# A change to a kernel

A Trainium2 kernel in raw Bass. Each change is traced through the code before it is run; then its result is given, and at the end why.

## The inputs

From the reference program:

~~~python
kernel_name = 'mk_audio_tower_d1_tok_audfeat512_r4_aff45f'
~~~

The reference program's inputs, by name, type and shape:

~~~text
x: float32 [32, 256, 64]
L0_tok_W: float32 [128, 320]
L0_tok_b: float32 [128]
L0_tok_gamma: float32 [128]
L0_tok_beta: float32 [128]
L0_attn_qkv_w: float32 [128, 384]
L0_attn_qkv_b: float32 [384]
L0_attn_rpb: float32 [16, 25]
L0_attn_proj_w: float32 [128, 128]
L0_attn_proj_b: float32 [128]
L0_ffn_Wg: float32 [128, 8]
L0_ffn_bg: float32 [8]
L0_ffn_W1: float32 [8, 128, 512]
L0_ffn_b1: float32 [8, 512]
L0_ffn_W2: float32 [8, 512, 128]
L0_ffn_b2: float32 [8, 128]
~~~

## The kernel

This version passes the check below. Parts that the changes do not touch are left out, as marked.

~~~python
import concourse.bass as bass
from concourse import mybir
from concourse.alu_op_type import AluOpType as ALU
from contextlib import ExitStack
F32 = mybir.dt.float32
F16 = mybir.dt.float16
I32 = mybir.dt.int32
ACT = mybir.ActivationFunctionType
AX = mybir.AxisListType
B, S, D = 32, 256, 64
TAPS = 5
L = S - TAPS + 1
C = 128
# ... lines 14 to 17 left out
NE, FF = 8, 512
FC = FF // C
# ... lines 20 to 22 left out
CT = CB * L
NC = B // CB
TT = 126
TPC = CT // TT
NT = NC * TPC
SUB = 63
NG = CT // SUB
# ... lines 30 to 35 left out
TOP = 2
BLK = 384
SPT = BLK // 128
NB = (TOP * NTOK + NE * (BLK - 1)) // BLK
REGION = NTOK + BLK
# ... lines 41 to 44 left out
XSCALE = 64.0
WSCALE = 64.0
# ... lines 47 to 53 left out
ALONE = NC - 4
GATED = [(c, c + 1) for c in range(0, ALONE, 2)] + [(c,) for c in range(ALONE, NC)]
# ... lines 56 to 61 stand in the diff
TILE_BUF = [c % 4 if c < 8 else c % 2 for c in range(NC)]
UNDER_PV = KS
POOL_ADDS = {c: (0, 1) for c in range(NC)} | {NC - 2: (0,), NC - 1: ()}
# ... lines 65 to 79 stand in the diff
        row *= n
    return bass.AP(tensor=t[:].tensor, offset=offset + part0 * row, ap=[[row, parts], *[list(d) for d in dims]])
def tower(nc, x, tok_W, tok_b, tok_gamma, tok_beta, qkv_w, qkv_b, rpb, proj_w, proj_b,
          Wg, bg, W1, b1, W2, b2, out):
    ctx = ExitStack()
    with ctx:
        def sb(name, shape, dt=F32):
            return ctx.enter_context(nc.sbuf_tensor(name, shape, dt))
        def sem(name):
            return ctx.enter_context(nc.semaphore(name))
        ident = sb("ident", [128, 128])
# ... lines 91 to 102 left out
        wg_sb = sb("wg_sb", [C, NE])
# ... lines 104 to 111 left out
        before = sb("before", [TT, TT], F16)
        ones16 = sb("ones16", [TT, TT], F16)
# ... lines 114 to 150 left out
        gxT = sb("gxT", [C, CT])
# ... lines 152 to 161 left out
        xrow = [[sb(f"xrow{j}_{i}", [TT, TPC, ROW]) for i in range(3)] +
                [view(pool_mem, TT, 4 * FF + j * TPC * ROW, [ROW, TPC], [1, ROW])] for j in range(TOP)]
        lg = sb("lg", [TT, GTILES, NE])
# ... lines 165 to 173 left out
        counted = sb("counted", [TT, NGR + 1, NE], F16)
        fresh = sb("fresh", [TT, NE], F16)
        weight = sb("weight", [TT, TOP, NT])
        tb_id = sb("tb_id", [SEGS, NB])
        tb_upto = sb("tb_upto", [SEGS, SEGS])
        tb_expert = sb("tb_expert", [1, SEGS])
        tb_m = sb("tb_m", [SEGS, 2])
# ... lines 181 to 198 stand in the diff
        halves1 = view(qk[1], C, 0, [1, NW // 2]).bitcast(F16)
        w1_hi, w1_lo, w2_hi, w2_lo = (h.rearrange("c (e f) -> c e f", e=NE) for h in (
            halves0[:, 0:NW], halves0[:, NW:2 * NW], halves0[:, 2 * NW:3 * NW], halves1))
        xb = [view(pool_mem, 128, i * SPT * ROW, [ROW, SPT], [1, ROW]) for i in range(4)]
        xh, xl = ([view(t, C, i * BLK // 2, [1, BLK // 2]).bitcast(F16) for i in range(2)] for t in (q_copy, xnT[0]))
        FB = FC * BLK
        act32 = [view(chan, C, i * FB, [1, FB]) for i in range(2)]
        act_hi = [view(chan, C, 2 * FB + i * FB, [1, FB // 2]).bitcast(F16) for i in range(2)]
        act_lo = [view(chan, C, 2 * FB + i * FB + FB // 2, [1, FB // 2]).bitcast(F16) for i in range(2)]
# ... lines 208 to 213 left out
        banks = ctx.enter_context(nc.psum_tensor("banks", [128, 8 * 512], F32))
        bank = [banks[:, 512 * i:512 * i + 512] for i in range(8)]
# ... lines 216 to 251 left out
        s_v = sem("s_v")
# ... lines 253 to 256 left out
        s_sc = sem("s_sc")
# ... lines 258 to 262 left out
        s_pv = sem("s_pv")
# ... lines 264 to 266 left out
        s_res = sem("s_res")
# ... lines 268 to 280 left out
        s_gxT = sem("s_gxT")
        s_lg = sem("s_lg")
        s_lgb = sem("s_lgb")
        s_rank = sem("s_rank")
        s_slot = sem("s_slot")
        s_scat = [sem(f"s_scat{i}") for i in range(4)]
# ... lines 287 to 293 stand in the diff
        s_wld = [sem(f"s_wld{i}") for i in range(WBUF)]
# ... lines 295 to 298 left out
        s_whalves = sem("s_whalves")
        s_xb = [sem(f"s_xb{i}") for i in range(4)]
        s_row = [sem(f"s_row{i}") for i in range(2)]
        s_xbT = sem("s_xbT")
        s_xh = sem("s_xh")
        s_xl = sem("s_xl")
        s_ids = sem("s_ids")
        s_h = sem("s_h")
        s_gelu = sem("s_gelu")
        s_hi32 = sem("s_hi32")
        s_act_hi = sem("s_act_hi")
        s_split = sem("s_split")
        s_y = sem("s_y")
        s_ev = sem("s_ev")
# ... lines 313 to 320 left out
        def wait(eng, semaphore, value):
            if isinstance(value, int) and value <= 0:
                return
            eng.wait_ge(semaphore, value)
# ... lines 325 to 334 left out
        def wait_alone(eng, semaphore, value):
            wait(eng, semaphore, value)
            if not isinstance(value, int):
                eng.sem_inc(s_passed, 1)
# ... lines 339 to 363 left out
        def chan_cols(c):
            return chan[:, bass.ds(c * CT, CT)]
        x_flat = x.rearrange("b s d -> (b s) d")
# ... lines 367 to 377 stand in the diff
        ADDS = len(STEPS)
        SUMS = (0, 1, 8, 9, 12)
        SMS = 5
# ... lines 381 to 384 left out
        def _(sp):
# ... lines 386 to 443 left out
            sp.dma_start(halves0[:, :].rearrange("c (h n) -> c h n", h=3),
                         w_halves[0:3].rearrange("h c e f -> c h (e f)")).then_inc(s_whalves, 16)
            sp.dma_start(halves1[:, :], w_halves[3].rearrange("c e f -> c (e f)")).then_inc(s_whalves, 16)
            sp.wait_ge(s_gconst, N_GCONST)
# ... lines 448 to 469 stand in the diff
                                 ).then_inc(s_xb[n % 4], 16)
            def fetch(c):
                u, n = c % 4, min(NEEDED[c], NB)
# ... lines 473 to 499 left out
        def _(pool):
# ... lines 501 to 590 left out
            def attention(c, par, inside):
# ... lines 592 to 595 left out
                if inside(-3) and c - 3 < ALONE:
# ... lines 597 to 603 stand in the diff
# ... lines 604 to 621 left out
        def _(pe):
# ... lines 623 to 720 left out
            def spread(c, between):
# ... lines 722 to 740 left out
                pe.wait_ge(s_sc, SMS * c + SMS)
                for g in range(NG):
                    if g > 1:
# ... lines 744 to 778 stand in the diff
                nc.tensor.matmul(t, ones16[:, :], counted[:, i, :], start=True, stop=False)
                for a in range(TPC):
                    ins = nc.tensor.matmul(t, ones16[:, :], chosen[:, a, :], start=False, stop=(a == TPC - 1))
# ... lines 782 to 792 stand in the diff
                        pe.wait_ge(s_add_dve, added_by_dve(c, b))
                    for t in range(2 * b, 2 * b + 2):
                        dst = bank[6][0:TT, C * t:C * t + C]
                        for j in SUMS:
                            nc.tensor.matmul(dst, pv[:, CT * j + TT * t:CT * j + TT * t + TT], proj_sb[:, :],
# ... lines 798 to 827 stand in the diff
                    nc.tensor.matmul(r[:, t:n, :], ones16[:, :], chosen[:, 0:n - t, :], start=False, stop=False)
# ... lines 829 to 844 stand in the diff
                    spread(c, between)
                else:
                    for g in range(NG):
# ... lines 848 to 857 stand in the diff
# ... lines 858 to 879 left out
# ... lines 880 to 929 stand in the diff
                    inner(b, u % 2, held["inner"])
                if inside(-1):
# ... lines 932 to 942 stand in the diff
            act.wait_ge(s_wT, 1)
            nc.scalar.activation(w_tap[:, 0:2, :].rearrange("p a o -> p (a o)"), bank[7][:, 0:256], ACT.Copy,
                                 scale=WSCALE)
# ... lines 946 to 1018 left out
            def deviations_again(g):
# ... lines 1020 to 1022 left out
                nc.scalar.activation(grstd[g % 2][:, :], gln[:, :], ACT.Exp, scale=-0.5).then_inc(s_grstd, 1)
            def token_rows(g):
# ... lines 1025 to 1030 stand in the diff
                    if j == 0:
# ... lines 1032 to 1035 left out
                ins.then_inc(s_rows, 1)
# ... lines 1037 to 1043 stand in the diff
                nc.scalar.copy(xnT[n % 2][:, :], bank[0][:, 0:CT]).then_inc(s_xnT, 1)
# ... lines 1045 to 1064 left out
            def keep_values(n):
# ... lines 1066 to 1071 stand in the diff
                nc.scalar.activation(pr[:, 0:n, :], lg[:, 0:n, :], ACT.Exp).then_inc(s_gexp, 1)
            def attention(c, par, inside):
# ... lines 1074 to 1078 left out
                if inside(3) and c + 3 > 1:
# ... lines 1080 to 1086 stand in the diff
                if c - 1 in ENDS_WITH:
# ... lines 1088 to 1146 left out
            over_chunks(attention)
# ... lines 1148 to 1158 stand in the diff
                    e = nc.scalar.value_load(tab_e[0:1, bass.ds(b, 1)], min_val=0, max_val=NE - 1)
                    wait(act, s_split, FC * (b - 1))
# ... lines 1161 to 1189 left out
        def _(dve):
# ... lines 1191 to 1215 left out
            for n in range(HALF):
                V.tensor_copy(bias[0:32, 0:HALF - n, n], rel_bias[0:32, KS + HALF:KS + 2 * HALF - n]
# ... lines 1218 to 1223 stand in the diff
            dve.wait_ge(s_bias_half, 2 * HALF + 2)
            V.tensor_tensor(bias_lo[:, :, :], bias[:, :, :], bias_hi[:, :, :], ALU.subtract).then_inc(s_bias_half, 1)
# ... lines 1226 to 1337 left out
                return view(t, TT, 0, [1, n], [0, NE])
# ... lines 1339 to 1345 stand in the diff
                dve.wait_ge(s_lgb, GATED[i][-1] + 1)
                V.tensor_reduce(gm[:, 0:n], lg[:, 0:n, :], AX.X, ALU.max).then_inc(s_g, 1)
# ... lines 1348 to 1374 left out
            def second_pick(group, i):
# ... lines 1376 to 1386 left out
                elif i == 4:
                    ins = V.tensor_tensor(h, ranks_of(n), per_tile(gm, n), ALU.is_equal)
                elif i == 5:
                    ins = V.tensor_tensor(chosen[:, 0:n, :], hot[:, 0, 0:n, :], h, ALU.add)
                else:
                    ins = V.tensor_tensor(weight[:, 1, t0:t0 + n], gs[:, 0:n], weight[:, 0, t0:t0 + n], ALU.mult)
                ins.then_inc(s_g, 1)
            def slot_step(group, i):
                n = tiles_of(group)
# ... lines 1396 to 1402 stand in the diff
                    V.tensor_tensor(hit[:, :, 0:n, :].rearrange("p j t e -> p j (t e)"),
                                    hot[:, :, 0:n, :].rearrange("p j t e -> p j (t e)"),
                                    view(slot, TT, 0, [0, TOP], [1, n * NE]), ALU.mult).then_inc(s_slot, 1)
# ... lines 1406 to 1416 left out
                elif i == 5:
# ... lines 1418 to 1420 left out
                    V.tensor_copy(idx[group % 4][:, :, 0:n], pos[:, :, 0:n]).then_inc(s_slot, 1)
            n = [0]
            def step(ins):
# ... lines 1424 to 1483 stand in the diff
                        dve.wait_ge(s_lnst, NC)
                        variances(1, rest)
                    if c == 0 and g == 6:
# ... lines 1487 to 1507 stand in the diff
                if inside(-1):
# ... lines 1509 to 1513 left out
                if gated is not None:
                    gate_sum(gated)
                    gate_reciprocal(gated)
# ... lines 1517 to 1526 stand in the diff
# ... lines 1527 to 1539 left out
                if gated is not None and c != NC - 1:
                    for i in range(7):
# ... lines 1542 to 1547 stand in the diff
# ... lines 1548 to 1567 left out
            def result_rows(b, buf):
                if b >= 4:
# ... lines 1570 to 1579 stand in the diff
                                None, ALU.mult).then_inc(s_hi32, 1)
# ... lines 1581 to 1595 left out
            def experts(b, u, inside):
# ... lines 1597 to 1601 left out
                if inside(0):
                    result_rows(b, u % 4)
                    for (c, j), at in ADDED_AT.items():
                        if at == b:
                            add_result(c, j)
# ... lines 1607 to 1613 stand in the diff
                    upper(b, u % 2, 3)
# ... lines 1615 to 1627 stand in the diff
                first, second = (comb[c % 4][:, j, :].rearrange("p (t c) -> p t c", t=TPC) for j in range(TOP))
                rows = tile_rows(tokens, c)
                done = LATE[0] + 2 * i
# ... lines 1631 to 1656 left out
~~~

## The check

Each version is built for the chip and then run in the instruction-level simulator with its race detector on. The run must end, and the outputs must be finite and agree with the reference within bounds. A version can fail by a data race, a semaphore race, a deadlock, NaN or inf, wrong values, a read of memory that it has not written, or a refusal by the build. The simulator fills memory that was never written with NaN and refuses most reads of bytes that still belong to an earlier tile. The race detector takes semaphore waits and drains, with what follows from them, as order. Queue order serves between TensorE's matmuls and transposes, except in the row-tile case below; on another engine it does not order a compute instruction's write after an earlier compute instruction's read, whatever the distance. It also counts as data races, when nothing orders them, two engines on one PSUM bank and 32-partition quadrant, reads included; two matmuls from different row tiles of one tiling mode into one bank and quadrant; and two Pool instructions in which different Q7 cores both read or both write the same 16 partitions, the cores being counted from each operand's start partition. A wait on an engine's compute instruction covers its earlier compute instructions. Most reads of SBUF or PSUM bytes last written under another tensor's name are refused, padding included.

## Change 1, to the kernel above

~~~diff
--- before.py
+++ after.py
@@ -56,6 +56,9 @@
 GATE_OF = {c: i for i, cs in enumerate(GATED) for c in cs}
 ENDS_WITH = {cs[-1]: i for i, cs in enumerate(GATED)}
 GTILES = 2 * TPC
+GT_BANK = [5 if g == NC - 1 else 0 for g in range(NC)]
+LG_BANK = [5 if g >= NC - 2 else 0 for g in range(NC)]
+RANK_BANK = [{NC - 2: 7, NC - 1: 6}.get(cs[0], 3) for cs in GATED]
 Q_BANK = {n: 5 if n == 1 else 1 for n in range(NC)}
 V_BANK = {n: 4 if n < 2 else 1 for n in range(NC)}
 TILE_BANK = [4 + c % 4 if c < 8 else 6 + c % 2 for c in range(NC)]
@@ -65,15 +68,16 @@
 NGR = len(GATED)
 SEGS = NGR * NE
 EARLY = 8
-KNOWN = GATE_OF[NC - 3] + 1
-LEVELS = (NC - 5, NC - 4, NC - 3)
-NEEDED = [(TOP * CT * (GATED[GATE_OF[c]][-1] + 1) + NE * (BLK - 1)) // BLK for c in range(NC)]
+KNOWN = GATE_OF[ALONE - 1] + 1
+SENT_KNOWN, SENT_ALL = 1, 2
+NEEDED = [max((TOP * CT * (GATED[GATE_OF[c]][-1] + 1) + NE * (BLK - 1)) // BLK, EARLY + NE) for c in range(NC)]
 FETCH_AT = [n + 6 + c % 2 for c, n in enumerate(NEEDED)]
 STORE_AT = [FETCH_AT[c] + 5 + c % 2 for c in range(NC)]
 LATE = [c for c in range(NC) if STORE_AT[c] > NB + 2]
 SCALED_AT = {(c, j): FETCH_AT[c] - 1 + c % 2 + j for c in range(NC) if c not in LATE for j in range(TOP)}
 ADDED_AT = {cj: at + 1 for cj, at in SCALED_AT.items()}
 ROUND_UP = 2.0 ** 23
+ROUND_SIGNED = 1.5 * 2.0 ** 23
 def view(t, parts, offset, *dims, part0=0):
     row = 1
     for n in t.shape[1:]:
@@ -181,18 +185,18 @@
         tb_new = sb("tb_new", [SEGS, 1])
         tb_end = sb("tb_end", [SEGS, 1])
         tb_start = sb("tb_start", [SEGS, 1])
-        tb_vals = sb("tb_vals", [SEGS, 6])
-        tb_counts = sb("tb_counts", [TT, len(LEVELS), KNOWN * NE], F16)
-        tb_full = sb("tb_full", [SEGS, len(LEVELS)])
-        tb_late = sb("tb_late", [1, len(LEVELS), EARLY])
-        tb_need = sb("tb_need", [1, EARLY])
+        tb_vals = sb("tb_vals", [SEGS, 3])
+        tb_each = sb("tb_each", [KNOWN * NE, NE])
+        tb_same = sb("tb_same", [KNOWN * NE, SEGS])
+        tb_taken = sb("tb_taken", [KNOWN * NE, 1])
+        tb_gone = sb("tb_gone", [SEGS, 1])
         tb_has = sb("tb_has", [SEGS, NB])
         tb_e = sb("tb_e", [1, NB])
         tb_u = sb("tb_u", [1, NB])
         tab_e = sb("tab_e", [1, NB], I32)
-        tab_row = sb("tab_row", [1, NB, 2], I32)
+        tab_row = sb("tab_row", [1, NB], I32)
         gelu_table = sb("gelu_table", [1, 1])
-        first_row = [sb(f"first_row{i}", [1, 2], I32) for i in range(2)]
+        first_row = [sb(f"first_row{i}", [1, 1], I32) for i in range(2)]
         tab_pad = sb("tab_pad", [1, NE], I32)
         NW = NE * FF
         halves0 = view(qk[0], C, 0, [1, 3 * NW // 2]).bitcast(F16)
@@ -287,7 +291,7 @@
         s_total = sem("s_total")
         s_table = sem("s_table")
         s_tab_pad = sem("s_tab_pad")
-        s_tb_counts = sem("s_tb_counts")
+        s_same = sem("s_same")
         s_level = sem("s_level")
         s_pads = sem("s_pads")
         s_pad_last = sem("s_pad_last")
@@ -367,11 +371,14 @@
         out_flat = out.rearrange("b t c -> (b t) c")
         N_PAR = 5
         N_GCONST = 25
-        EARLY_NEW, EARLY_HAS, TABLE_EARLY = 8, 14, 22
-        REST_NEW, REST_HAS, TABLE = 5, 10, 22 + 15
-        RANKS = 320
+        EARLY_NEW, EARLY_HAS, TABLE_EARLY = 5, 10, 16
+        REST_NEW, REST_HAS, TABLE = 6, 12, 16 + 17
+        EARLY_AT, EARLY_ROWS = 448, 456
+        RANKS = 448
         GS = 15
         SLS = 6
+        def X_BANK(b):
+            return 2 if b == 0 else 4
         ROUTES = 16 * TOP * TPC
         ACT_HI = (1, 2)
         STEPS = ((0, 4, 4), (8, 10, 2), (0, 2, 2))
@@ -448,22 +455,19 @@
             sp.dma_start(slots[NE * REGION:NE * REGION + BLK, :].rearrange("(k p) c -> p k c", p=128), pad[:, :, :]
                          ).then_inc(s_pad_last, 16)
             sp.wait_ge(s_table, TABLE_EARLY)
+            sp.wait_ge(s_level, SENT_KNOWN)
             def load_block(b, u, inside):
                 if inside(3):
                     n = b + 3
                     if n == EARLY:
                         sp.wait_ge(s_table, TABLE)
-                    width = 2 if n < EARLY else 1
-                    sp.dma_start(first_row[n % 2][:, 0:width], tab_row[0:1, n, 0:width]).then_inc(s_row[n % 2], 16)
+                    sp.dma_start(first_row[n % 2][:, :], tab_row[0:1, n:n + 1]).then_inc(s_row[n % 2], 16)
                 if inside(2):
                     n = b + 2
                     sp.wait_ge(s_row[n % 2], 16 * (n // 2) + 16)
                     row = nc.sync.value_load(first_row[n % 2][0:1, 0:1], min_val=0, max_val=NE * REGION)
-                    if n < EARLY:
-                        level = nc.sync.value_load(first_row[n % 2][0:1, 1:2], min_val=1, max_val=len(LEVELS) + 1)
-                        wait_alone(sp, s_level, level)
-                    elif n == EARLY:
-                        sp.wait_ge(s_level, len(LEVELS) + 1)
+                    if n == EARLY:
+                        sp.wait_ge(s_level, SENT_ALL)
                     wait(sp, s_xbT, n - 3)
                     wait(sp, s_ids, n - 3)
                     sp.dma_start(xb[n % 4][:, :, :], slots[bass.ds(row, BLK), :].rearrange("(k p) c -> p k c", p=128)
@@ -597,7 +601,7 @@
                     send(c - 3)
                 if inside(-2) and c - 2 >= ALONE:
                     send(c - 2)
-                    if c - 3 in LEVELS:
+                    if c - 3 == ALONE - 1:
                         landed(c - 3)
             for i in range(NC):
                 split_weight(i)
@@ -744,35 +748,49 @@
                         upper_half(g)
                     half(g, p_lo, False).then_inc(s_px, 1)
                     between(g)
-            def table_counts(groups):
-                n = NE * groups
-                pe.wait_ge(s_slot, SLS * groups)
-                if groups == KNOWN:
-                    pe.wait_ge(s_tb_counts, 1)
-                else:
-                    pe.wait_ge(s_table, TABLE_EARLY)
-                    pe.wait_ge(s_tab_pad, 1)
+            def early_counts():
+                n = NE * KNOWN
+                pe.wait_ge(s_slot, SLS * KNOWN)
+                pe.wait_ge(s_v, NC)
                 for col, upto in enumerate((1, 0)):
-                    nc.tensor.matmul(bank[7][0:n, col:col + 1],
-                                     counted[:, upto:upto + groups, :].rearrange("p i e -> p (i e)"), ones16[:, 0:1],
+                    nc.tensor.matmul(bank[1][0:n, EARLY_AT + col:EARLY_AT + col + 1],
+                                     counted[:, upto:upto + KNOWN, :].rearrange("p i e -> p (i e)"), ones16[:, 0:1],
                                      start=True, stop=True)
-                if groups == KNOWN:
-                    for i in range(len(LEVELS)):
-                        nc.tensor.matmul(bank[7][0:n, 4 + i:5 + i], tb_counts[:, i, :], ones16[:, 0:1], start=True, stop=True)
-                nc.tensor.matmul(bank[7][0:n, 2:3], tb_expert[:, 0:n], ident[0:1, 0:1], start=True, stop=True
+                nc.tensor.matmul(bank[1][0:n, EARLY_AT + 2:EARLY_AT + 3], tb_expert[:, 0:n], ident[0:1, 0:1],
+                                 start=True, stop=True).then_inc(s_total, 1)
+            def early_ends():
+                n = NE * KNOWN
+                pe.wait_ge(s_table, EARLY_NEW)
+                nc.tensor.matmul(bank[1][0:n, EARLY_AT + 3:EARLY_AT + 4], tb_upto[0:n, 0:n], tb_new[0:n, :],
+                                 start=True, stop=True).then_inc(s_total, 1)
+            def early_rows():
+                n = NE * KNOWN
+                pe.wait_ge(s_table, EARLY_HAS)
+                for j in range(2):
+                    ins = nc.tensor.matmul(bank[1][0:1, EARLY_ROWS + EARLY * j:EARLY_ROWS + EARLY * j + EARLY],
+                                           tb_vals[0:n, j:j + 1], tb_has[0:n, 0:EARLY], start=True, stop=True)
+                ins.then_inc(s_total, 1)
+            def rest_counts():
+                pe.wait_ge(s_slot, SLS * NGR)
+                pe.wait_ge(s_table, TABLE_EARLY)
+                pe.wait_ge(s_same, 2)
+                pe.wait_ge(s_tab_pad, 1)
+                for col, upto in enumerate((1, 0)):
+                    nc.tensor.matmul(bank[7][0:SEGS, col:col + 1],
+                                     counted[:, upto:upto + NGR, :].rearrange("p i e -> p (i e)"), ones16[:, 0:1],
+                                     start=True, stop=True)
+                nc.tensor.matmul(bank[7][0:SEGS, 4:5], tb_same[:, :], tb_taken[:, :], start=True, stop=True)
+                nc.tensor.matmul(bank[7][0:SEGS, 2:3], tb_expert[:, :], ident[0:1, 0:1], start=True, stop=True
                                  ).then_inc(s_total, 1)
-            def table_ends(groups, done):
-                n = NE * groups
-                pe.wait_ge(s_table, done)
-                nc.tensor.matmul(bank[7][0:n, 3:4], tb_upto[0:n, 0:n], tb_new[0:n, :], start=True, stop=True
+            def rest_ends():
+                pe.wait_ge(s_table, TABLE_EARLY + REST_NEW)
+                nc.tensor.matmul(bank[7][0:SEGS, 3:4], tb_upto[:, :], tb_new[:, :], start=True, stop=True
                                  ).then_inc(s_total, 1)
-            def table_rows(groups, done):
-                n = NE * groups
-                lo, hi = (0, EARLY) if groups == KNOWN else (EARLY, NB)
-                pe.wait_ge(s_table, done)
-                for j in range(6 if groups == KNOWN else 3):
-                    ins = nc.tensor.matmul(bank[7][0:1, 64 * (j + 1) + lo:64 * (j + 1) + hi], tb_vals[0:n, j:j + 1],
-                                           tb_has[0:n, lo:hi], start=True, stop=True)
+            def rest_rows():
+                pe.wait_ge(s_table, TABLE_EARLY + REST_HAS)
+                for j in range(3):
+                    ins = nc.tensor.matmul(bank[7][0:1, 64 * (j + 1) + EARLY:64 * (j + 1) + NB], tb_vals[:, j:j + 1],
+                                           tb_has[:, EARLY:NB], start=True, stop=True)
                 ins.then_inc(s_total, 1)
             def totals(i):
                 t = bank[7][0:TT, NE:2 * NE]
@@ -782,11 +800,7 @@
                 ins.then_inc(s_total, 1)
             def project(c):
                 pe.wait_ge(s_pv, NG * c + NG)
-                if c == NC - 1:
-                    table_counts(KNOWN)
                 for b in range(CB):
-                    if c == NC - 1 and b == 1:
-                        table_ends(KNOWN, EARLY_NEW)
                     if b in POOL_ADDS[c]:
                         pe.wait_ge(s_add, added_by_pool(c, b))
                     else:
@@ -798,30 +812,35 @@
                                              start=(j == SUMS[0]), stop=False)
                         ins = nc.tensor.matmul(dst, add_rows[:, :], tokens[:, c * TPC + t, :], start=False, stop=True)
                     ins.then_inc(s_proj, 1)
-                if c == NC - 1:
-                    table_rows(KNOWN, EARLY_HAS)
             def gate_transposes(g, tiles):
                 if tiles[0] == 0:
                     pe.wait_ge(s_xrow, g + 1)
                     pe.wait_ge(s_xnT, min(g + 5, NC))
                     wait(pe, s_lgb, g)
                 for t in tiles:
-                    ins = nc.tensor.transpose(bank[0][:, TT * t:TT * t + TT], xrow[0][g % 4][:, t, 0:C],
+                    ins = nc.tensor.transpose(bank[GT_BANK[g]][:, TT * t:TT * t + TT], xrow[0][g % 4][:, t, 0:C],
                                               ident[0:TT, 0:TT])
                 if tiles[-1] == TPC - 1:
                     ins.then_inc(s_gT, 1)
             def gate_logits(g):
                 pe.wait_ge(s_gxT, g + 1)
+                wait(pe, s_lgb, g)
+                if g == NC - 2:
+                    pe.wait_ge(s_pv, NG * NC)
                 for t in range(TPC):
-                    ins = nc.tensor.matmul(bank[0][0:TT, NE * t:NE * t + NE], gxT[:, TT * t:TT * t + TT], wg_sb[:, :],
+                    ins = nc.tensor.matmul(bank[LG_BANK[g]][0:TT, NE * t:NE * t + NE], gxT[:, TT * t:TT * t + TT], wg_sb[:, :],
                                            start=True, stop=True)
                 ins.then_inc(s_lg, 1)
             def ranks(i, first):
                 n = tiles_of(i)
-                r = bank[3][0:TT, RANKS:RANKS + n * NE].rearrange("p (t e) -> p t e", t=n)
+                r = bank[RANK_BANK[i]][0:TT, RANKS:RANKS + n * NE].rearrange("p (t e) -> p t e", t=n)
                 if first:
                     pe.wait_ge(s_g, GS * i + GS - 1)
                     wait(pe, s_slot, SLS * i)
+                    if RANK_BANK[i] == 7:
+                        pe.wait_ge(s_pv, NG * NC)
+                    elif RANK_BANK[i] == 6:
+                        pe.wait_ge(s_res, NC)
                     pe.wait_ge(s_sc, SMS * min(GATED[i][-1] + 3, NC))
                     nc.tensor.matmul(r, before[:, :], chosen[:, 0:n, :], start=True, stop=False)
                 for t in range(1, n // 2) if first else range(n // 2, n):
@@ -829,16 +848,60 @@
                 if not first:
                     nc.tensor.matmul(r, ones16[:, :], view(counted, TT, NE * i, [0, n], [1, NE]), start=False, stop=True
                                      ).then_inc(s_rank, 1)
+            def block_transposes(b, buf):
+                pe.wait_ge(s_xb[buf], 4 * (b - buf) + 16)
+                wait(pe, s_xl, b)
+                if b == 0:
+                    pe.wait_ge(s_sc, SMS * NC)
+                for t in range(SPT):
+                    ins = nc.tensor.transpose(bank[X_BANK(b)][:, 128 * t:128 * t + 128], xb[buf][:, t, 0:C], ident[:, :])
+                ins.then_inc(s_xbT, 1)
+            def inner(b, par, e):
+                pe.wait_ge(s_xl, b + 1)
+                for i in range(FC):
+                    if b == 0 and i == FC - 1:
+                        pe.wait_ge(s_slot, SLS * (NGR - 3) + 1)
+                    wait(pe, s_gelu, FC * (b - 1) + i + 1)
+                    of_expert = (slice(None), bass.ds(e, 1), slice(C * i, C * i + C))
+                    hi, lo = (w[of_expert].rearrange("p a c -> p (a c)") for w in (w1_hi, w1_lo))
+                    dst = bank[i][:, 0:BLK]
+                    nc.tensor.matmul(dst, hi, xh[par][:, :], start=True, stop=False)
+                    nc.tensor.matmul(dst, hi, xl[par][:, :], start=False, stop=False)
+                    nc.tensor.matmul(dst, lo, xh[par][:, :], start=False, stop=True
+                                     ).then_inc(s_h, 1)
+            def outer(b, par, e):
+                pe.wait_ge(s_split, FC * b + FC)
+                wait(pe, s_ev, b - 1)
+                for t in range(SPT):
+                    for i in range(FC):
+                        of_expert = (slice(None), bass.ds(e, 1), slice(C * i, C * i + C))
+                        hi, lo = (w[of_expert].rearrange("p a c -> p (a c)") for w in (w2_hi, w2_lo))
+                        a = BLK * i + 128 * t
+                        dst = bank[5 + par][:, 128 * t:128 * t + 128]
+                        nc.tensor.matmul(dst, act_hi[par][:, a:a + 128], hi,
+                                         start=(i == 0), stop=False)
+                        nc.tensor.matmul(dst, act_hi[par][:, a:a + 128], lo,
+                                         start=False, stop=False)
+                        ins = nc.tensor.matmul(dst, act_lo[par][:, a:a + 128], hi,
+                                               start=False, stop=(i == FC - 1))
+                ins.then_inc(s_y, 1)
+            def expert_of(b):
+                return nc.tensor.value_load(tab_e[0:1, bass.ds(b, 1)], min_val=0, max_val=NE - 1)
+            held = {}
             def attention(c, par, inside):
                 def between(g):
                     if g == 1 and inside(2):
                         queries(c + 2)
                     if g < TPC and inside(3) and c + 3 > 1:
                         transposes(c + 3, (g,))
+                    if g == 2 and c - 2 == NC - 1:
+                        block_transposes(1, 1)
                     if g in (2, 3) and c - 2 in ENDS_WITH:
                         ranks(ENDS_WITH[c - 2], g == 2)
                     if g == 3 and c - 2 == NC - 1:
                         totals(NGR - 1)
+                    if g == 4 and c == NC - 1:
+                        block_transposes(0, 0)
                     if g > 4 and inside(-1):
                         gate_transposes(c - 1, ((0,), (1,), (2, 3))[g - 5])
                 if inside(0):
@@ -848,10 +911,21 @@
                         between(g)
                 if inside(1):
                     scores(c + 1)
+                if c == NC - 2:
+                    early_counts()
                 if inside(-1):
                     gate_logits(c - 1)
+                if c == NC - 2:
+                    early_ends()
+                if c == NC - 1:
+                    pe.wait_ge(s_whalves, 32)
+                    pe.wait_ge(s_table, TABLE_EARLY)
+                    held["inner"] = expert_of(0)
+                    inner(0, 0, held["inner"])
                 if inside(0):
                     project(c)
+                if c == NC - 2:
+                    early_rows()
                 if inside(3) and c + 3 > 0:
                     keys(c + 3)
                 if inside(2):
@@ -880,50 +954,10 @@
             for c in range(13, NC):
                 tiles(c)
             over_chunks(attention)
-            pe.wait_ge(s_whalves, 32)
-            pe.wait_ge(s_table, TABLE_EARLY)
-            def block_transposes(b, buf):
-                pe.wait_ge(s_xb[buf], 4 * (b - buf) + 16)
-                wait(pe, s_xl, b)
-                for t in range(SPT):
-                    ins = nc.tensor.transpose(bank[4][:, 128 * t:128 * t + 128], xb[buf][:, t, 0:C], ident[:, :])
-                ins.then_inc(s_xbT, 1)
-            def inner(b, par, e):
-                pe.wait_ge(s_xl, b + 1)
-                for i in range(FC):
-                    if b == 0 and i == FC - 1:
-                        pe.wait_ge(s_slot, SLS * (NGR - 1) + 1)
-                    wait(pe, s_gelu, FC * (b - 1) + i + 1)
-                    of_expert = (slice(None), bass.ds(e, 1), slice(C * i, C * i + C))
-                    hi, lo = (w[of_expert].rearrange("p a c -> p (a c)") for w in (w1_hi, w1_lo))
-                    dst = bank[i][:, 0:BLK]
-                    nc.tensor.matmul(dst, hi, xh[par][:, :], start=True, stop=False)
-                    nc.tensor.matmul(dst, hi, xl[par][:, :], start=False, stop=False)
-                    nc.tensor.matmul(dst, lo, xh[par][:, :], start=False, stop=True
-                                     ).then_inc(s_h, 1)
-            def outer(b, par, e):
-                pe.wait_ge(s_split, FC * b + FC)
-                wait(pe, s_ev, b - 1)
-                for t in range(SPT):
-                    for i in range(FC):
-                        of_expert = (slice(None), bass.ds(e, 1), slice(C * i, C * i + C))
-                        hi, lo = (w[of_expert].rearrange("p a c -> p (a c)") for w in (w2_hi, w2_lo))
-                        a = BLK * i + 128 * t
-                        dst = bank[5 + par][:, 128 * t:128 * t + 128]
-                        nc.tensor.matmul(dst, act_hi[par][:, a:a + 128], hi,
-                                         start=(i == 0), stop=False)
-                        nc.tensor.matmul(dst, act_hi[par][:, a:a + 128], lo,
-                                         start=False, stop=False)
-                        ins = nc.tensor.matmul(dst, act_lo[par][:, a:a + 128], hi,
-                                               start=False, stop=(i == FC - 1))
-                ins.then_inc(s_y, 1)
-            def expert_of(b):
-                return nc.tensor.value_load(tab_e[0:1, bass.ds(b, 1)], min_val=0, max_val=NE - 1)
-            held = {}
             def experts(b, u, inside):
-                if inside(1):
+                if inside(1) and b >= 1:
                     block_transposes(b + 1, (u + 1) % 4)
-                if inside(0):
+                if inside(0) and b > 0:
                     if b == EARLY:
                         pe.wait_ge(s_table, TABLE)
                     held["inner"] = expert_of(b)
@@ -932,11 +966,11 @@
                     outer(b - 1, (u - 1) % 2, held["outer"])
                 held["outer"] = held.get("inner")
                 if b == 0:
-                    table_counts(NGR)
+                    rest_counts()
                 elif b == 1:
-                    table_ends(NGR, TABLE_EARLY + REST_NEW)
+                    rest_ends()
                 elif b == 2:
-                    table_rows(NGR, TABLE_EARLY + REST_HAS)
+                    rest_rows()
             over_blocks(nc.tensor, experts)
         @block.scalar
         def _(act):
@@ -1025,6 +1059,8 @@
                 act.wait_ge(s_gnmr, g + 1)
                 earlier_sent(act, g)
                 for j in range(TOP):
+                    if j == 1 and g == NC - 1:
+                        rows_transposed(g)
                     for t in range(TPC):
                         ins = nc.scalar.activation(xrow[j][g % 4][:, t, 0:C], tokens[0:TT, g * TPC + t, :], ACT.Identity,
                                                    bias=gnmr[g % 2][:, t:t + 1], scale=grstd[g % 2][:, t:t + 1])
@@ -1037,7 +1073,7 @@
             def rows_transposed(g):
                 act.wait_ge(s_gT, g + 1)
                 wait(act, s_lg, g)
-                nc.scalar.copy(gxT[:, :], bank[0][:, 0:CT]).then_inc(s_gxT, 1)
+                nc.scalar.copy(gxT[:, :], bank[GT_BANK[g]][:, 0:CT]).then_inc(s_gxT, 1)
             def keep_transposed(n):
                 act.wait_ge(s_xnTp, n + 1)
                 wait(act, s_vp, n - 1)
@@ -1066,6 +1102,11 @@
                 act.wait_ge(s_vp, n + 1)
                 wait(act, s_pv, NG * (n - 1))
                 padded(v[n % 2], V_BANK[n], qkv_b_c[:, 2:3]).then_inc(s_v, 1)
+            def upper_input(b):
+                act.wait_ge(s_xbT, b + 1)
+                wait(act, s_h, FC * (b - 1))
+                nc.scalar.activation(xh[b % 2][:, :], bank[X_BANK(b)][:, 0:BLK], ACT.Copy, scale=XSCALE
+                                     ).then_inc(s_xh, 1)
             def gate_exponentials(i):
                 n = tiles_of(i)
                 act.wait_ge(s_g, GS * i + 2)
@@ -1080,7 +1121,9 @@
                     keep_transposed(c + 3)
                 if inside(4) and c + 4 > 1:
                     normalise(c + 4)
-                if inside(-1):
+                if c == NC - 1:
+                    upper_input(0)
+                if inside(-1) and c - 1 < NC - 1:
                     rows_transposed(c - 1)
                 if inside(1):
                     exponentials(c + 1)
@@ -1148,11 +1191,8 @@
             nc.scalar.activation(gelu_table[:, :], ident[0:1, 0:1], ACT.Gelu_apprx_tanh)
             act.wait_ge(s_table, TABLE_EARLY)
             def experts(b, u, inside):
-                if inside(1):
-                    act.wait_ge(s_xbT, b + 2)
-                    wait(act, s_h, FC * b)
-                    nc.scalar.activation(xh[(u + 1) % 2][:, :], bank[4][:, 0:BLK], ACT.Copy, scale=XSCALE
-                                         ).then_inc(s_xh, 1)
+                if inside(1) and b >= 0:
+                    upper_input(b + 1)
                 if inside(0):
                     if b == EARLY:
                         act.wait_ge(s_table, TABLE)
@@ -1218,6 +1258,11 @@
                               ).then_inc(s_bias_half, 1)
                 V.tensor_copy(bias[32:64, KS - HALF + n:KS, SUB - 1 - n], rel_bias[32:64, n:HALF]
                               ).then_inc(s_bias_half, 1)
+            V.tensor_reduce(tb_each[:, :], view(ident, KNOWN * NE, 0, [1, NE], [NE, KNOWN]), AX.X, ALU.add
+                            ).then_inc(s_same, 1)
+            dve.wait_ge(s_same, 1)
+            V.tensor_copy(tb_same[:, :].rearrange("p (i e) -> p i e", e=NE), view(tb_each, KNOWN * NE, 0, [0, NGR], [1, NE])
+                          ).then_inc(s_same, 1)
             dve.wait_ge(s_bias_half, 2 * HALF)
             V.tensor_copy(bias_hi[:, :, :], bias[:, :, :]).then_inc(s_bias_half, 1)
             V.tensor_copy(ident16[:, :], ident[:, :]).then_inc(s_bias_half, 1)
@@ -1339,7 +1384,8 @@
             def gate_bias(g):
                 at = TPC * (g - GATED[GATE_OF[g]][0])
                 dve.wait_ge(s_lg, g + 1)
-                V.tensor_tensor(lg[:, at:at + TPC, :], bank[0][0:TT, 0:TPC * NE].rearrange("p (t e) -> p t e", t=TPC),
+                V.tensor_tensor(lg[:, at:at + TPC, :],
+                                bank[LG_BANK[g]][0:TT, 0:TPC * NE].rearrange("p (t e) -> p t e", t=TPC),
                                 view(bg_sb, TT, 0, [0, TPC], [1, NE]), ALU.add).then_inc(s_lgb, 1)
             def gate_less_max(i):
                 n = tiles_of(i)
@@ -1396,7 +1442,7 @@
                 if i == 0:
                     dve.wait_ge(s_rank, group + 1)
                     V.tensor_tensor(slot[:, 0:n, :],
-                                    bank[3][0:TT, RANKS:RANKS + n * NE].rearrange("p (t e) -> p t e", t=n),
+                                    bank[RANK_BANK[group]][0:TT, RANKS:RANKS + n * NE].rearrange("p (t e) -> p t e", t=n),
                                     view(region, TT, 0, [0, n], [1, NE]), ALU.add).then_inc(s_slot, 1)
                 elif i == 1:
                     dve.wait_ge(s_slot, SLS * group + 1)
@@ -1424,60 +1470,77 @@
                 n[0] += 1
                 ins.then_inc(s_table, 1)
                 dve.wait_ge(s_table, n[0])
-            def table_new(groups, total):
-                r = slice(0, NE * groups)
-                dve.wait_ge(s_total, total)
-                step(V.tensor_scalar(tb_m[r, :], bank[7][r, 0:2], 1.0 / BLK, (BLK / 2 - 0.25) / BLK, ALU.mult, ALU.add))
-                step(V.tensor_scalar(tb_m[r, :], tb_m[r, :], ROUND_UP, None, ALU.add))
-                step(V.tensor_scalar(tb_m[r, :], tb_m[r, :], ROUND_UP, None, ALU.subtract))
-                step(V.tensor_copy(tb_vals[r, 0:1], bank[7][r, 2:3]))
-                if groups == KNOWN:
-                    step(V.tensor_scalar(tb_full[r, :], bank[7][r, 4:4 + len(LEVELS)], 1.0 / BLK,
-                                         -(BLK / 2 - 0.25) / BLK, ALU.mult, ALU.add))
-                    step(V.tensor_scalar(tb_full[r, :], tb_full[r, :], ROUND_UP, None, ALU.add))
-                    step(V.tensor_scalar(tb_vals[r, 3:6], tb_full[r, :], ROUND_UP, None, ALU.subtract))
+            def early_new():
+                r = slice(0, NE * KNOWN)
+                dve.wait_ge(s_total, 1)
+                step(V.tensor_scalar(tb_m[r, :], bank[1][r, EARLY_AT:EARLY_AT + 2], 1.0 / BLK,
+                                     -(BLK / 2 - 0.25) / BLK, ALU.mult, ALU.add))
+                step(V.tensor_scalar(tb_m[r, :], tb_m[r, :], ROUND_SIGNED, None, ALU.add))
+                step(V.tensor_scalar(tb_m[r, :], tb_m[r, :], ROUND_SIGNED, None, ALU.subtract))
+                step(V.tensor_copy(tb_vals[r, 0:1], bank[1][r, EARLY_AT + 2:EARLY_AT + 3]))
                 step(V.tensor_tensor(tb_new[r, :], tb_m[r, 0:1], tb_m[r, 1:2], ALU.subtract))
-            def table_has(groups, total):
-                r = slice(0, NE * groups)
-                lo, hi = (0, EARLY) if groups == KNOWN else (EARLY, NB)
-                dve.wait_ge(s_total, total)
-                step(V.tensor_copy(tb_end[r, :], bank[7][r, 3:4]))
+            def early_has():
+                r = slice(0, NE * KNOWN)
+                dve.wait_ge(s_total, 2)
+                step(V.tensor_copy(tb_end[r, :], bank[1][r, EARLY_AT + 3:EARLY_AT + 4]))
                 step(V.tensor_tensor(tb_start[r, :], tb_end[r, :], tb_new[r, :], ALU.subtract))
                 step(V.tensor_tensor(tb_vals[r, 1:2], tb_m[r, 1:2], tb_start[r, :], ALU.subtract))
-                if groups == KNOWN:
-                    step(V.memset(tb_vals[:, 2:3], 1.0))
-                step(V.tensor_scalar(tb_has[r, lo:hi], tb_id[r, lo:hi], tb_start[r, 0:1], None, ALU.is_ge))
-                step(V.scalar_tensor_tensor(tb_has[r, lo:hi], tb_id[r, lo:hi], tb_end[r, 0:1], tb_has[r, lo:hi],
+                step(V.tensor_scalar(tb_has[r, 0:EARLY], tb_id[r, 0:EARLY], tb_start[r, 0:1], None, ALU.is_ge))
+                step(V.scalar_tensor_tensor(tb_has[r, 0:EARLY], tb_id[r, 0:EARLY], tb_end[r, 0:1], tb_has[r, 0:EARLY],
                                             ALU.is_lt, ALU.mult))
-            def table_blocks(groups, total):
-                lo, hi = (0, EARLY) if groups == KNOWN else (EARLY, NB)
-                dve.wait_ge(s_total, total)
-                experts_of, first_of, live = (bank[7][0:1, 64 * j + lo:64 * j + hi] for j in (1, 2, 3))
-                e, u = tb_e[0:1, lo:hi], tb_u[0:1, lo:hi]
-                step(V.tensor_scalar(tab_e[:, lo:hi], experts_of, float(NE), float(NE - 1), ALU.add, ALU.min))
+            def early_taken():
+                step(V.tensor_scalar(tb_taken[:, :], tb_start[0:NE * KNOWN, :], -1.0, float(EARLY), ALU.mult, ALU.add))
+                step(V.tensor_scalar(tb_taken[:, :], tb_taken[:, :], 0.0, tb_new[0:NE * KNOWN, 0:1], ALU.max, ALU.min))
+            def early_blocks():
+                dve.wait_ge(s_total, 3)
+                experts_of, first_of = (bank[1][0:1, EARLY_ROWS + EARLY * j:EARLY_ROWS + EARLY * j + EARLY] for j in range(2))
+                e, u = tb_e[0:1, 0:EARLY], tb_u[0:1, 0:EARLY]
+                step(V.tensor_scalar(tab_e[:, 0:EARLY], experts_of, float(NE), float(NE - 1), ALU.add, ALU.min))
                 step(V.tensor_scalar(e, experts_of, float(NE), float(REGION), ALU.add, ALU.mult))
-                step(V.tensor_tensor(u, live, tb_id[0:1, lo:hi], ALU.mult))
+                step(V.tensor_tensor(u, first_of, tb_id[0:1, 0:EARLY], ALU.add))
+                step(V.scalar_tensor_tensor(tab_row[:, 0:EARLY], u, float(BLK), e, ALU.mult, ALU.add))
+            def rest_new():
+                dve.wait_ge(s_total, 5)
+                step(V.tensor_copy(tb_gone[:, :], bank[7][0:SEGS, 4:5]))
+                step(V.tensor_scalar(tb_m[:, :], bank[7][0:SEGS, 0:2], 1.0 / BLK, (BLK / 2 - 0.25) / BLK, ALU.mult, ALU.add))
+                step(V.tensor_scalar(tb_m[:, :], tb_m[:, :], ROUND_UP, None, ALU.add))
+                step(V.tensor_scalar(tb_m[:, :], tb_m[:, :], ROUND_UP, tb_gone[:, 0:1], ALU.subtract, ALU.max))
+                step(V.tensor_copy(tb_vals[:, 0:1], bank[7][0:SEGS, 2:3]))
+                step(V.tensor_tensor(tb_new[:, :], tb_m[:, 0:1], tb_m[:, 1:2], ALU.subtract))
+            def rest_has():
+                at = slice(EARLY, NB)
+                dve.wait_ge(s_total, 6)
+                step(V.tensor_scalar(tb_end[:, :], bank[7][0:SEGS, 3:4], float(EARLY), None, ALU.add))
+                step(V.tensor_tensor(tb_start[:, :], tb_end[:, :], tb_new[:, :], ALU.subtract))
+                step(V.tensor_tensor(tb_vals[:, 1:2], tb_m[:, 1:2], tb_start[:, :], ALU.subtract))
+                step(V.memset(tb_vals[:, 2:3], 1.0))
+                step(V.tensor_scalar(tb_has[:, at], tb_id[:, at], tb_start[:, 0:1], None, ALU.is_ge))
+                step(V.scalar_tensor_tensor(tb_has[:, at], tb_id[:, at], tb_end[:, 0:1], tb_has[:, at],
+                                            ALU.is_lt, ALU.mult))
+            def rest_blocks():
+                at = slice(EARLY, NB)
+                dve.wait_ge(s_total, 7)
+                experts_of, first_of, live = (bank[7][0:1, 64 * j + EARLY:64 * j + NB] for j in (1, 2, 3))
+                e, u = tb_e[0:1, at], tb_u[0:1, at]
+                step(V.tensor_scalar(tab_e[:, at], experts_of, float(NE), float(NE - 1), ALU.add, ALU.min))
+                step(V.tensor_scalar(e, experts_of, float(NE), float(REGION), ALU.add, ALU.mult))
+                step(V.tensor_tensor(u, live, tb_id[0:1, at], ALU.mult))
                 step(V.tensor_tensor(u, first_of, u, ALU.add))
-                if groups == KNOWN:
-                    step(V.tensor_tensor(tb_late[:, :, :], view(banks, 1, 512 * 7 + 64 * 4, [64, len(LEVELS)], [1, EARLY]),
-                                         view(tb_u, 1, 0, [0, len(LEVELS)], [1, EARLY]), ALU.is_le))
-                    step(V.tensor_reduce(tb_need[:, :], view(tb_late, 1, 0, [1, EARLY], [EARLY, len(LEVELS)]), AX.X,
-                                         ALU.add))
-                    step(V.tensor_scalar(view(tab_row, 1, 1, [2, EARLY]), tb_need[:, :], 1.0, None, ALU.add))
-                step(V.scalar_tensor_tensor(view(tab_row, 1, 2 * lo, [2, hi - lo]), u, float(BLK), e, ALU.mult, ALU.add))
-            def counts_by_segment():
-                dve.wait_ge(s_slot, SLS * KNOWN)
-                V.tensor_copy(tb_counts[:, :, :].rearrange("p l (i e) -> p l i e", e=NE),
-                              view(counted, TT, NE * (GATE_OF[LEVELS[0]] + 1), [NE, len(LEVELS)], [0, KNOWN], [1, NE])
-                              ).then_inc(s_tb_counts, 1)
+                step(V.scalar_tensor_tensor(tab_row[:, at], u, float(BLK), e, ALU.mult, ALU.add))
             def pad_rows():
                 dve.wait_ge(s_total, 4)
                 V.tensor_tensor(tab_pad[:, :], bank[7][0:1, NE:2 * NE], region[0:1, :], ALU.add).then_inc(s_tab_pad, 1)
+            def lower_input(b, par):
+                dve.wait_ge(s_xh, b + 1)
+                V.scalar_tensor_tensor(xl[par][:, :], bank[X_BANK(b)][:, 0:BLK], XSCALE, xh[par][:, :], ALU.mult,
+                                       ALU.subtract).then_inc(s_xl, 1)
             def attention(c, par, inside):
                 def slots_between(g):
                     if c - 2 in ENDS_WITH and 4 <= g:
                         for i in ((0,), (1,), (2, 3), (4, 5))[g - 4]:
                             slot_step(ENDS_WITH[c - 2], i)
+                    if c == NC - 1 and g == 6:
+                        lower_input(0, 0)
                     if c == 0 and g < 3:
                         tile_stats(13 + g)
                     if c == 0 and g == 3:
@@ -1487,21 +1550,19 @@
                         shifts_of_rest(rest)
                 if inside(0):
                     weigh(c, par, slots_between)
-                    if c == NC - 1:
-                        counts_by_segment()
                     add_up(c)
                 elif c - 2 in ENDS_WITH:
                     for i in range(6):
                         slot_step(ENDS_WITH[c - 2], i)
-                    if c == NC:
-                        table_blocks(KNOWN, 3)
-                        assert n[0] == TABLE_EARLY
-                    elif c == NC + 1:
+                    if c == NC + 1:
                         pad_rows()
                 if inside(2):
                     products(c + 2, par, 0)
                 if inside(1):
                     softmax_less_max(c + 1)
+                if c == NC - 2:
+                    early_new()
+                    assert n[0] == EARLY_NEW
                 if inside(2):
                     products(c + 2, par, 1)
                 gated = ENDS_WITH.get(c - 1)
@@ -1517,10 +1578,8 @@
                     first_pick(gated, 0)
                 if inside(1):
                     softmax_scale(c + 1)
-                if c == NC - 1:
-                    table_new(KNOWN, 1)
-                    assert n[0] == EARLY_NEW
-                    table_has(KNOWN, 2)
+                if c == NC - 2:
+                    early_has()
                     assert n[0] == EARLY_HAS
                 if gated is not None and c == NC - 1:
                     for i in range(1, 4):
@@ -1542,6 +1601,10 @@
                         second_pick(gated, i)
                 if inside(0) and c < NC - 1:
                     residual_shift(c)
+                if c == NC - 2:
+                    early_taken()
+                    early_blocks()
+                    assert n[0] == TABLE_EARLY
             dve.wait_ge(s_gconst, N_GCONST)
             products(0, 0, 0)
             products(0, 0, 1)
@@ -1570,10 +1633,6 @@
                     dve.wait_ge(s_ysc[buf], sent(b - 4))
                 V.tensor_copy(ids[buf][:, :], xb[buf][:, :, C:C + 1].bitcast(I32).rearrange("p k a -> p (k a)")
                               ).then_inc(s_ids, 1)
-            def lower_input(b, par):
-                dve.wait_ge(s_xh, b + 1)
-                V.scalar_tensor_tensor(xl[par][:, :], bank[4][:, 0:BLK], XSCALE, xh[par][:, :], ALU.mult,
-                                       ALU.subtract).then_inc(s_xl, 1)
             def upper(b, par, i):
                 dve.wait_ge(s_gelu, FC * b + i + 1)
                 V.tensor_scalar(act_hi[par][:, BLK * i:BLK * i + BLK], act32[par][:, BLK * i:BLK * i + BLK], HSCALE,
@@ -1607,7 +1666,7 @@
                     wait(dve, s_y, b - 1)
                     upper(b, u % 2, 0)
                     lower(b, u % 2, 0)
-                if inside(1):
+                if inside(1) and b >= 0:
                     lower_input(b + 1, (u + 1) % 2)
                 if inside(0):
                     lower(b, u % 2, 1)
@@ -1615,13 +1674,13 @@
                     lower(b, u % 2, 2)
                     lower(b, u % 2, 3)
                 if b == 0:
-                    table_new(NGR, 5)
+                    rest_new()
                     assert n[0] == TABLE_EARLY + REST_NEW
                 elif b == 1:
-                    table_has(NGR, 6)
+                    rest_has()
                     assert n[0] == TABLE_EARLY + REST_HAS
                 elif b == 2:
-                    table_blocks(NGR, 7)
+                    rest_blocks()
                     assert n[0] == TABLE
             over_blocks(V, experts)
             for i, c in enumerate(LATE):
~~~

### Trace

1. Hunks, in order.
   - Constants: `GT_BANK`, `LG_BANK`, `RANK_BANK`; `KNOWN`, `SENT_KNOWN/ALL`; `NEEDED` gets a floor of 16; `ROUND_SIGNED`.
   - Tables: `tb_vals` narrower; `tb_each`, `tb_same`, `tb_taken`, `tb_gone` new; `tab_row`, `first_row` lose a column.
   - Semaphores: `s_same` replaces `s_tb_counts`. Counts become 5/10/16 and 6/12/17; `RANKS` 320→448; `X_BANK`.
   - SP: one `s_level` wait before the blocks. Pool: `landed` once.
   - PE: early table in bank 1 at c=14; block 0 transposes and `inner(0)` at c=15; block 1 transposes at c=17.
   - ACT: `upper_input(0)` at c=15; `rows_transposed(15)` inside `token_rows`.
   - DVE: `tb_each/tb_same`, new table functions, `lower_input(0)` at c=15, g=6.

2. Numbers. `project` and the gate tiles imply CB=2, TPC=4, CT=504, NC=16, NG=8. ALONE=12, GATED has 6 pairs and 4 singles, NGR=10, SEGS=80, KNOWN=6, 48 known segments, NB=(16128+3064)//384=49.

3. Are the eight early blocks always live? Known entries are 12·1008=12096; full blocks are at least (12096−3064)/384=23.5, so 24. The missing `live` factor is harmless. Floor: count/384−191.75/384 plus 1.5·2^23 rounds to an integer; count 0 gives −0.499→0, 383 gives 0.498→0, 384 gives 0.501→1. The signed constant keeps the spacing at 1 for a negative term.

4. Does the rest table continue it? `tb_each[p,e]` sums `ident[p, e+8i]`, giving 1 where p%8==e; `tb_same` [48,80] repeats it; `tb_same.T @ tb_taken` is blocks taken per expert. `tb_taken=min(max(8−start,0),new)` totals 8. `max(ceil, gone)` for both ends makes differences skip taken blocks, and `tb_end` adds 8. Total stays sum of ceils ≤49.

5. Is `NEEDED` sufficient? If group i lies before the eighth early block's group, gone is at least floor per expert, so at most 8+8=16 blocks are needed, the new floor. Otherwise gone ≤ ceil and the old bound holds. Pair (0,1) rises 13→16, the next pair stays 18.

6. The higher floor moves c=0,1 to fetch 22, 23, beside c=2 at 24. SCALED_AT is then (1,0)@23, (1,1)@24, (2,0)@23, (2,1)@24, interleaved; stores of c=1 and c=2 both fall at 29. Could a count assume chunk order? `add_result`, the scaling and the store waits are in left-out lines. The late section's `done = LATE[0] + 2 * i` suggests one increment per earlier chunk, and (1,1) still precedes (2,1) within step 25. A scaled count of 2c+j+1 would also be covered, because add(2,0) waits for 5 before add(1,1). This stays a residual risk.

7. Step counts. `early_new` 5, `early_has` 5, `early_taken` 2, `early_blocks` 4: 16. `rest_new` 6, `rest_has` 6, `rest_blocks` 5: 17. The assertions agree. `s_total`: early 1, 2, 3 at c=14, `totals` 4 at c=17, rest 5, 6, 7.

8. Bank 1 at c=14. Does a `values(15)` reader remain? `pe.wait_ge(s_v, NC)` closes it. Columns 448–451 and 456–471 fit. Each PE write follows the previous DVE reads: `early_ends` after table 5, `early_rows` after table 10, `inner` i=1 after 16. The Trainium skill requires PSUM to be ordered by bank and quadrant; these waits do so.

9. Cycle at c=14? DVE `early_new` needs `early_counts`, which follows `scores(15)` and needs slot 36 (DVE c=13). `early_rows` follows `project(14)`, whose adds on DVE, those of (14,1), precede it; those of (14,0) are Pool's. No cycle.

10. Block 0 load. SP waits table 16 and level 1; Pool at c=14 sends 11, 12 then `landed(11)`, needing slot steps inside `weigh(14)`. Pool's last add is (14,0), awaited by `project(14)` before `early_rows`, hence before table 16. The w_halves DMA stands before this on SP; its hidden wait must not need spread(15). `qk` is last read by `scores(15)` at c=14 as far as printed, but the wait itself is left out.

11. `block_transposes(0,0)` in bank 2: `s_sc` 80 closes earlier readers. ACT writes `xh[0]` in `q_copy`, whose products fed scores(15). DVE writes `xl[0]` in `xnT[0]`, last holding n=14, used by PE at c=12. `inner` then waits `s_xl` 1 before bank 2.

12. Bank 0: gate_transposes(14) is read by ACT; `gate_logits(14)` waits `s_gxT` 15 before `inner` i=0. Bank 3: rank groups 0–7; `inner` i=3 waits slot 7·6+1=43, group 7's read, done by DVE at c=15, g=4. `RANKS` at 448..511 fits in the bank; the scores layout is left out.

13. Bank 5: `gate_logits(14)` waits `s_pv` 128; transposes(15) wait `s_lgb` 15; logits(15) wait `s_gxT` 16. Bank 7: rank group 8 after `s_pv` 128; totals follow `ranks(9)`'s wait of slot 54. Bank 6: ranks(9) after `s_res` 16. Bank 4 for block 1 is free after `s_pv`.

14. `rows_transposed(15)` inside `token_rows(15)` needs PE c=16 to pass ranks(8), which needs ACT's gate_exponentials(8). At c=15 that call is under `c - 1 in ENDS_WITH`, apparently ahead of the token rows; its exact place is left out. The guard `c - 1 < NC - 1` prevents a second call.

15. Expert loop: b≥1 transposes 2 onward; b=0 keeps `held["inner"]` and passes it to `held["outer"]`. ACT and DVE start at block 1. One use each. `tb_same` is written after `ident` is already usable (the next copies read it without a new wait), and PE waits `s_same` 2.

16. Forecast: arithmetic, counts and bank handovers close. The riskiest new access is `inner(0)` over banks 0–3 during c=15, closed by table 16, `s_gxT` 15, `s_xl` 1 and slot 43. Remaining doubt is in left-out lines: the interleaved scaling and store counts, and SP's wait before w_halves. A pass is expected.

Verdict before the run: it passes the check (chance of passing: 73 in 100).

### Result

The version passed the check. It also gave the right result on a Trainium2 chip.

## Why change 1 passed

A near version deadlocked:

~~~text
DeadlockException: Deadlock detected!
simulate(): machine quiescent with 23 timeline(s) still parked — deadlock:
  core 0 I-13313: parked on SemWait { wait: SyncWait { sync_type: semaphore, id: 196, ant_name: Some("s_xbT"), wait_mode: sem_ge_imm, wait_value: Some(3), wait_reg: None }, receive_overhead_ns: 4 }
  core 0 I-17495: parked on SemWait { wait: SyncWait { sync_type: semaphore, id: 201, ant_name: Some("s_gelu"), wait_mode: sem_ge_imm, wait_value: Some(5), wait_reg: None }, receive_overhead_ns: 7 }
[cut]
~~~

From that version to this one:

~~~diff
--- before.py
+++ after.py
@@ -956,5 +956,5 @@
             over_chunks(attention)
             def experts(b, u, inside):
-                if inside(1) and 1 < b + 1:
+                if inside(1) and b >= 1:
                     block_transposes(b + 1, (u + 1) % 4)
                 if inside(0) and b > 0:
@@ -1192,5 +1192,5 @@
             act.wait_ge(s_table, TABLE_EARLY)
             def experts(b, u, inside):
-                if inside(1) and 1 < b + 1:
+                if inside(1) and b >= 0:
                     upper_input(b + 1)
                 if inside(0):
@@ -1667,5 +1667,5 @@
                     upper(b, u % 2, 0)
                     lower(b, u % 2, 0)
-                if inside(1) and 1 < b + 1:
+                if inside(1) and b >= 0:
                     lower_input(b + 1, (u + 1) % 2)
                 if inside(0):
~~~

Moving the first blocks into `attention` splits each block's chain at different places. PE makes both transposes there (`block_transposes(0, 0)`, `block_transposes(1, 1)`), so `experts` resumes at block 2 with `b >= 1`. ACT and DVE do only block 0 there (`upper_input(0)`, `lower_input(0, 0)`), so at b=0 they must still do block 1. The guard `inside(1) and b >= 0` does that.

The near version used `1 < b + 1` on all three engines. On PE this equals `b >= 1`. On ACT and DVE it skips `upper_input(1)` and `lower_input(1, 1)`, so `s_xl` stays at 1. At b=1 `block_transposes(2, 2)` does `wait(pe, s_xl, 2)` and PE stops (likely; its line is not in the printed part). ACT then sits in `upper_input(2)` at `act.wait_ge(s_xbT, 3)`, as printed. That wait comes ahead of block 1's Gelus, so DVE's `upper(1, 1, 0)` never sees `s_gelu` reach 4·1+0+1=5, also as printed.

The deciding rule comes from the code: every awaited count needs its increments, so each block needs one call per engine. The message confirms the two counts.

The trace in hindsight. The forecast was right. Step 15 decided it: PE resumes at block 2, "ACT and DVE start at block 1. One use each." It did not follow the `s_xl`, `s_xbT` and `s_gelu` counts that depend on this, and step 16 named `inner(0)` as the riskiest access instead. One wording in step 15 is false: "the next copies read it without a new wait". The copy into `ident16` follows `dve.wait_ge(s_bias_half, 2 * HALF)`; that wait counts the bias copies, not Pool's writes of `ident`. The other counts hold. Steps 6, 10, 11, 12 and 14 rested partly on left-out lines; the pass settles their doubts for the check: the interleaved adds, SP's wait before `w_halves`, the earlier users of `xnT[0]`, the scores layout, the Gate exponential's place.

To carry over. When the first trips of a pipelined loop are moved ahead of it, list for each engine which blocks it has already done, and set each loop guard from that engine's own list, then check that the next semaphore counts can be reached.
